# A change to a kernel

A Trainium2 kernel in raw Bass. Each change is traced through the code before it is run; then its result is given, and at the end why.

## The inputs

From the reference program:

~~~python
kernel_name = 'mk_decoder_preln_d4_seqx_r8_2d96be'
~~~

The reference program's inputs, by name, type and shape:

~~~text
x: float32 [4, 256, 256]
ctx_1024: float32 [4, 256, 128]
L0_attn_Wq: float32 [256, 256]
L0_attn_bq: float32 [256]
L0_attn_Wk: float32 [64, 256]
L0_attn_bk: float32 [64]
L0_attn_Wv: float32 [64, 256]
L0_attn_bv: float32 [64]
L0_attn_Wo: float32 [256, 256]
L0_attn_bo: float32 [256]
L0_xattn_in_proj_w: float32 [256, 128]
L0_xattn_conv_w: float32 [256, 1, 4]
L0_xattn_conv_b: float32 [256]
L0_xattn_x_proj_w: float32 [40, 256]
L0_xattn_dt_proj_w: float32 [256, 8]
L0_xattn_dt_proj_b: float32 [256]
L0_xattn_A_log: float32 [256, 16]
L0_xattn_D: float32 [256]
L0_ffn_ln1_w: float32 [256]
L0_ffn_wq: float32 [256, 2048]
L0_ffn_wk: float32 [256, 512]
L0_ffn_wv: float32 [256, 512]
L0_ffn_wo: float32 [2048, 256]
L0_ffn_ln2_w: float32 [256]
L0_ffn_gate_w: float32 [256, 8]
L0_ffn_w1: float32 [8, 256, 1024]
L0_ffn_w2: float32 [8, 1024, 256]
L0_ffn_w3: float32 [8, 256, 1024]
L1_attn_Wq: float32 [256, 256]
L1_attn_bq: float32 [256]
L1_attn_Wk: float32 [256, 256]
L1_attn_bk: float32 [256]
L1_attn_Wv: float32 [256, 256]
L1_attn_bv: float32 [256]
L1_attn_convq_w: float32 [256, 1, 3]
L1_attn_convq_b: float32 [256]
L1_attn_convk_w: float32 [256, 1, 3]
L1_attn_convk_b: float32 [256]
L1_attn_ssm_kernel: float32 [256, 256]
L1_attn_D_skip: float32 [256]
L1_attn_Wo: float32 [256, 256]
L1_attn_bo: float32 [256]
L1_xattn_in_proj_w: float32 [256, 128]
L1_xattn_conv_w: float32 [256, 4]
L1_xattn_conv_b: float32 [256]
L1_xattn_x_proj_w: float32 [40, 256]
L1_xattn_dt_proj_w: float32 [256, 8]
L1_xattn_dt_proj_b: float32 [256]
L1_xattn_A_log: float32 [256, 16]
L1_xattn_D: float32 [256]
L1_ffn_w_gating: float32 [2, 256, 1024]
L1_ffn_w_linear: float32 [1024, 256]
L2_attn_wq: float32 [512, 256]
L2_attn_wk: float32 [128, 256]
L2_attn_wv: float32 [64, 256]
L2_attn_wo: float32 [256, 256]
L2_attn_lambda_q1: float32 [8]
L2_attn_lambda_k1: float32 [8]
L2_attn_lambda_q2: float32 [8]
L2_attn_lambda_k2: float32 [8]
L2_xattn_Wq: float32 [256, 2048]
L2_xattn_Wk: float32 [128, 2048]
L2_xattn_Wv: float32 [128, 2048]
L2_xattn_Wo: float32 [2048, 256]
L2_xattn_gq: float32 [128]
L2_xattn_gk: float32 [128]
L2_ffn_ln1_w: float32 [256]
L2_ffn_ln2_w: float32 [256]
L2_ffn_kv_d_w: float32 [256, 64]
L2_ffn_q_d_w: float32 [256, 64]
L2_ffn_k_u_w: float32 [64, 128]
L2_ffn_v_u_w: float32 [64, 256]
L2_ffn_q_u_w: float32 [64, 128]
L2_ffn_rope_k_w: float32 [256, 128]
L2_ffn_rope_q_w: float32 [64, 128]
L2_ffn_o_w: float32 [256, 256]
L2_ffn_sh_gate: float32 [256, 128]
L2_ffn_sh_up: float32 [256, 128]
L2_ffn_sh_down: float32 [128, 256]
L2_ffn_r_gate: float32 [7, 256, 128]
L2_ffn_r_up: float32 [7, 256, 128]
L2_ffn_r_down: float32 [7, 128, 256]
L2_ffn_router_w: float32 [256, 7]
L2_ffn_router_b: float32 [7]
L3_attn_q_w: float32 [256, 256]
L3_attn_k_w: float32 [16, 256]
L3_attn_v_w: float32 [16, 256]
L3_attn_o_w: float32 [256, 256]
L3_xattn_Wq: float32 [128, 128]
L3_xattn_bq: float32 [128]
L3_xattn_Wk: float32 [128, 128]
L3_xattn_bk: float32 [128]
L3_ffn_gate_w: float32 [256, 768]
L3_ffn_up_w: float32 [256, 768]
L3_ffn_down_w: float32 [768, 256]
L3_ffn_gate_scale: float32 [768]
L3_ffn_up_scale: float32 [768]
L3_ffn_down_scale: float32 [256]
~~~

## The kernel

This version passes the check below. Parts that the changes do not touch are left out, as marked.

~~~python
import math
from contextlib import ExitStack
import numpy as np
import concourse.bass as bass
from concourse import mybir
F32 = mybir.dt.float32
F32R = mybir.dt.float32r
BF16 = mybir.dt.bfloat16
U32 = mybir.dt.uint32
I32 = mybir.dt.int32
ALU = mybir.AluOpType
ACT = mybir.ActivationFunctionType
AX = mybir.AxisListType
P = 128
NB = 4
S = 256
D = 256
# ... lines 18 to 24 left out
def nc_constants():
# ... lines 26 to 32 left out
    half = 1.0 / 10000.0 ** (np.arange(0, 8, 2, dtype=np.float32) / 8)
    ang = (np.arange(S, dtype=np.float32)[:, None] * half[None, :].astype(np.float32)).astype(np.float32)
# ... lines 35 to 46 left out
LAYOUT = {
    "l0a": [("wqkv", P, (2, 384)), ("wo", P, (2, 256)), ("bqkv", 1, (384,)), ("bo", 1, (256,))],
    "ssm": [("inp", P, (256,)), ("cw", P, (2, 4)), ("cb", P, (2,)), ("xw", P, (2, 40)), ("dtw", 8, (256,)), ("dtb", P, (2,)), ("alog", P, (2, 16)), ("dsk", P, (2,))],
# ... lines 50 to 64 left out
def pack_inputs(inp):
# ... lines 66 to 79 left out
    def ssm(p):
        return pk("ssm", dict(inp=g[p + "in_proj_w"].T, cw=kt(g[p + "conv_w"].reshape(256, 4)), cb=col(g[p + "conv_b"]),
                              xw=kt(g[p + "x_proj_w"].T), dtw=g[p + "dt_proj_w"].T,
                              dtb=col(g[p + "dt_proj_b"]), alog=kt(g[p + "A_log"]), dsk=col(g[p + "D"])))
# ... lines 84 to 136 left out
    def tick(self):
        self.sent += self.step
        return self.h, self.step
    def __call__(self, n):
        return self.h, self.base + n * self.step
    def now(self):
        return self.h, self.sent
class Kern:
# ... lines 145 to 155 left out
        self.cos = self.kf[:, 128:144].rearrange("p (q d) -> p q d", q=2)
        self.sin = self.kf[:, 144:160].rearrange("p (q d) -> p q d", q=2)
        self.ones = self.kf[:, 160:288]
        self.rank = self.kf[:, 288:352].rearrange("p (t e) -> p t e", t=NT)
        self.identb = self.kb[:, 0:128]
        self.mask_qk = self.kb[:, 128:256]
        self.mask_kq = self.kb[:, 256:384]
        self.onesb = self.kb[:, 384:512]
        self.ident_swap = self.kb[:, 512:640]
        self.mask_swap = self.kb[:, 640:768]
        self.w = {}
        self.scratch = {n: nc.dram_tensor("scratch_" + n, (NBLK * BLOCK, D), F32, kind="Internal").ap() for n in ("rows", "results")}
        self.bc_rows = nc.dram_tensor("scratch_bc", (32, TOK), F32, kind="Internal").ap()
    def sig(self, name, step=1):
        if name not in self.sigs:
            self.sigs[name] = Sig(self.nc, self.ctx, name, step)
        return self.sigs[name]
    def warm(self, bank, n):
        for _ in range(n):
            self.pe.matmul(bank, self.identb, self.kb[:, 0:512], start=True, stop=True)
    def barrier(self):
        self.nc.all_engine_barrier()
        for s in self.sigs.values():
            s.base = s.sent
    def buffers(self, cx, tag):
        def sb(name, shape, dt=F32):
            return cx.enter_context(self.nc.sbuf_tensor(tag + name, shape, dt))
        return sb
    def load(self, name, dst, src):
        self.sp.dma_start(dst, src).then_inc(*self.sig("ld_" + name, 16).tick())
    def loaded(self, name):
        return self.sigs["ld_" + name].now()
    def weights(self, stage, kind, dst=None, cx=None):
        total = sum(int(np.prod(s)) for _, _, s in LAYOUT[kind])
        t = dst if dst is not None else (cx or self.ctx).enter_context(self.nc.sbuf_tensor("w_" + stage, [P, total], F32))
        self.load(stage, t[:, 0:total], self.dram["w_" + stage])
        at, views = 0, {}
        for name, rows, shape in LAYOUT[kind]:
            n = int(np.prod(shape))
            v = t[0:rows, at:at + n]
            if len(shape) == 2:
                v = v.rearrange("p (a b) -> p a b", a=shape[0])
            views[name] = v
            at += n
        self.w[stage] = views
def start(k, cx):
    k.sel = k.buffers(cx, "")("sel", [P, 16, P], BF16)
    k.load("x", k.x[:, :, :], k.dram["x"])
    k.load("kf", k.kf[:, :], k.dram["k_f32"])
    k.load("ctx", k.ctxT[:, :], k.dram["ctxT"])
    k.weights("l0x", "ssm", cx=cx)
    k.weights("l0a", "l0a", cx=cx)
# ... lines 208 to 214 stand in the diff
    dve.wait_ge(*k.loaded("kf"))
    dve.tensor_copy(k.kb[:, 0:128], k.ident)
    dve.tensor_copy(k.kb[:, 128:384], k.kf[:, 368:624])
    dve.memset(k.kb[:, 384:512], 1.0)
    dve.tensor_copy(k.kb[:, 512:768], k.kf[:, 624:880])
    pool.wait_ge(*k.loaded("kf"))
    pool.tensor_copy(k.sel[:, :, :], k.kf[:, 352:368].unsqueeze(2).to_broadcast([P, 16, P]))
    dve.wait_ge(*k.loaded("x"))
class Norm:
    def __init__(self, k, cx, tag, dst, src):
        sb = k.buffers(cx, tag)
        self.k, self.dst, self.src = k, dst, src
        self.st, self.mv, self.r = sb("st", [P, NT, 6]), sb("mv", [P, NT, 2]), sb("r", [P, NT])
    def dve(self, rms, nth=1, half=False):
        k, dve, v = self.k, self.k.dve, self.k.sig("v")
        st, mv, r, dst, src = self.st, self.mv, self.r, self.dst, self.src
        ms, sq, xn = k.sig("mean_square"), k.sig("root"), k.sig("normed")
        for i in range(NT):
            dve.bn_stats(st[:, i, :], src[:, i, :]).then_inc(*v.tick())
        dve.wait_ge(*v.now())
        for i in range(NT):
            dve.bn_aggr(mv[:, i, :], st[:, i, :]).then_inc(*v.tick())
        dve.wait_ge(*v.now())
        if rms:
            dve.tensor_tensor(r[:, :], mv[:, :, 0], mv[:, :, 0], ALU.mult).then_inc(*v.tick())
            dve.wait_ge(*v.now())
            dve.tensor_tensor(r[:, :], r[:, :], mv[:, :, 1], ALU.add).then_inc(*v.tick())
            dve.wait_ge(*v.now())
            dve.tensor_scalar(r[:, :], r[:, :], EPS, None, ALU.add).then_inc(*ms.tick())
        else:
            dve.tensor_scalar(r[:, :], mv[:, :, 1], EPS, None, ALU.add).then_inc(*ms.tick())
        dve.wait_ge(*sq(nth))
        dve.reciprocal(r[:, :], r[:, :]).then_inc(*v.tick())
        dve.wait_ge(*v.now())
        if half:
            dve.tensor_scalar(r[:, :], r[:, :], 0.5, None, ALU.mult).then_inc(*v.tick())
            dve.wait_ge(*v.now())
        for i in range(NT):
            if rms:
                dve.tensor_scalar(dst[:, i, :], src[:, i, :], r[:, i:i + 1], None, ALU.mult).then_inc(*xn.tick())
            else:
                dve.tensor_scalar(dst[:, i, :], src[:, i, :], mv[:, i, 0:1], r[:, i:i + 1],
                                  ALU.subtract, ALU.mult).then_inc(*xn.tick())
    def act(self, nth=1):
        self.k.act.wait_ge(*self.k.sig("mean_square")(nth))
        self.k.act.activation(self.r[:, :], self.r[:, :], ACT.Sqrt).then_inc(*self.k.sig("root").tick())
QUARTERS = ((0, 0), (0, 4), (1, 0), (1, 4))
class Turned:
    def __init__(self, k, dst, src, scale=None):
        self.k, self.dst, self.src, self.scale = k, dst, src, scale
    def pe(self, ready):
        k, tp = self.k, self.k.sig("turned")
# ... lines 267 to 294 left out
def rope_dve(k, s, o, heads, half, off=0):
    dve, v = k.dve, k.sig("v")
    def tab(t, lo, n):
        return t[:, half, lo:lo + n].unsqueeze(1).to_broadcast([P, heads, n])
# ... lines 299 to 332 left out
class Scan:
    def __init__(self, k, cx, tag, wname):
        sb = k.buffers(cx, tag)
        self.k, self.tag, self.wname = k, tag, wname
        self.dt, self.du, self.y = sb("dt", [P, 2, NB, S]), sb("du", [P, 2, NB, S]), sb("y", [P, 2, NB, S])
        self.An = sb("A", [P, 2, 16])
        self.bs = [sb("bst", [P, NB, S], BF16), sb("cst", [P, NB, S], BF16)]
    def prepare(self):
        k, tag, N, PAD = self.k, self.tag, 16, 3
        pe, act, dve, pool = k.pe, k.act, k.dve, k.pool
        w, dt, du, y, An, bs = k.w[self.wname], self.dt, self.du, self.y, self.An, self.bs
        v, pv = k.sig("v"), k.sig("pool_chain")
        cleared, in_ps, in_sb = k.sig("cleared"), k.sig("inner_ps"), k.sig("inner_sb")
        conv, ex, u_ok = k.sig("conv"), k.sig("conv_act"), k.sig("u_ready")
        low_ps, low_sb, bc_ps, bc_out = k.sig("low_ps"), k.sig("low_sb"), k.sig("bc_ps"), k.sig("bc_out")
        dt_ps, dt_in, dt_ln = k.sig("dt_ps"), k.sig("dt_in"), k.sig("dt_ln")
        with ExitStack() as cx:
            sb = k.buffers(cx, tag)
            u, xp = sb("u", [P, 2, NB, S]), sb("xp", [P, 2, NB, PAD + S])
            t1, t2 = sb("t1", [P, 2, NB, S]), sb("t2", [P, 2, NB, S])
            wr, low = sb("wr", [P, 2, 2, 96]), sb("low", [8, TOK])
            uf = u[:, :, :, :].rearrange("p c b s -> p c (b s)")
            halves = (slice(0, HALF), slice(HALF, TOK))
            BC = [(hf, z) for hf in range(2) for z in range(2)]
            def at_pool():
                pool.wait_ge(*k.loaded(self.wname))
                pool.memset(xp[:, :, :, 0:PAD], 0.0).then_inc(*cleared.tick())
                pool.memset(bs[0][:, :, :], 0.0).then_inc(*cleared.tick())
                pool.memset(bs[1][:, :, :], 0.0).then_inc(*cleared.tick())
                pool.memset(wr[:, :, :, :], 0.0).then_inc(*pv.tick())
                pool.wait_ge(*pv.now())
                for r in range(3):
                    pool.tensor_copy(wr[:, :, 0, 32 * r:32 * r + N], w["xw"][:, :, 8:24]).then_inc(*cleared.tick())
                    pool.tensor_copy(wr[:, :, 1, 32 * r:32 * r + N], w["xw"][:, :, 24:40]).then_inc(*cleared.tick())
            def at_pe():
                pe.wait_ge(*k.loaded(self.wname))
                pe.wait_ge(*k.loaded("ctx"))
                for d in range(2):
                    for hf in range(2):
                        pe.matmul(k.ps[:, 2 * d + hf, :], w["inp"][:, d * P:(d + 1) * P], k.ctxT[:, halves[hf]],
                                  start=True, stop=True).then_inc(*in_ps.tick())
                pe.wait_ge(*u_ok(2))
                pe.wait_ge(*cleared(9))
                for hf in range(2):
                    for c in range(2):
                        last = pe.matmul(k.ps[0:8, 4 + hf, :], w["xw"][:, c, 0:8], uf[:, c, halves[hf]], start=c == 0, stop=c == 1)
                    last.then_inc(*low_ps.tick())
                for i, (hf, z) in enumerate(BC):
                    for c in range(2):
                        last = pe.matmul(k.ps[0:96, (6 + i) % 8, :], wr[:, c, z, :], uf[:, c, halves[hf]], start=c == 0, stop=c == 1)
                    last.then_inc(*bc_ps.tick())
                for d in range(2):
                    for hf in range(2):
                        pe.wait_ge(*low_sb(hf + 1))
                        pe.matmul(k.ps[:, 2 + 2 * d + hf, :], w["dtw"][:, d * P:(d + 1) * P], low[:, halves[hf]],
# ... lines 388 to 394 stand in the diff
                        act.copy(xp[:, d, 2 * hf:2 * hf + 2, PAD:PAD + S],
                                 k.ps[:, 2 * d + hf, :].rearrange("p (b s) -> p b s", s=S)).then_inc(*in_sb.tick())
                for d in range(2):
                    act.wait_ge(*conv(d + 1))
                    act.activation(t2[:, d], t1[:, d], ACT.Exp, scale=-1.0).then_inc(*ex.tick())
                for hf in range(2):
                    act.wait_ge(*low_ps(hf + 1))
                    act.copy(low[:, halves[hf]], k.ps[0:8, 4 + hf, :]).then_inc(*low_sb.tick())
                ac = k.sig("a_chain")
                for d in range(2):
                    for hf in range(2):
                        x = dt[:, d].rearrange("p b s -> p (b s)")[:, halves[hf]]
                        tf = xp[:, d].rearrange("p b s -> p (b s)")[:, halves[hf]]
                        act.wait_ge(*dt_in(2 * d + hf + 1))
                        act.activation(x, tf, ACT.Abs).then_inc(*ac.tick())
                        act.wait_ge(*ac.now())
                        act.activation(x, x, ACT.Exp, scale=-1.0).then_inc(*ac.tick())
# ... lines 412 to 418 stand in the diff
                    dve.wait_ge(*in_sb(2 * d + 2))
                    dve.tensor_scalar(t1[:, d], xp[:, d, :, PAD:PAD + S], w["cw"][:, d, 3:4], w["cb"][:, d:d + 1], ALU.mult, ALU.add).then_inc(*v.tick())
                    for j in range(3):
                        dve.wait_ge(*v.now())
                        dve.scalar_tensor_tensor(t1[:, d], xp[:, d, :, j:j + S], w["cw"][:, d, j:j + 1], t1[:, d],
                                                 ALU.mult, ALU.add).then_inc(*(v if j < 2 else conv).tick())
                for d in range(2):
                    dve.wait_ge(*ex(d + 1))
                    dve.tensor_scalar(t2[:, d], t2[:, d], 1.0, None, ALU.add).then_inc(*v.tick())
                    dve.wait_ge(*v.now())
                    dve.reciprocal(t2[:, d], t2[:, d]).then_inc(*v.tick())
                    dve.wait_ge(*v.now())
                    dve.tensor_tensor(u[:, d], t1[:, d], t2[:, d], ALU.mult).then_inc(*u_ok.tick())
                dve.wait_ge(*u_ok(2))
                for i, (hf, z) in enumerate(BC):
                    ps = k.ps[0:96, (6 + i) % 8, :]
                    hb, mb = t1[0:96, z, 0, :].bitcast(BF16), t1[0:96, z, 1, :].bitcast(BF16)
                    r1 = t2[0:96, z, 0:2, :].rearrange("p a b -> p (a b)")
                    out = bs[z][:, :, :].rearrange("p b s -> p (b s)")[:, halves[hf]]
                    dve.wait_ge(*bc_ps(i + 1))
                    dve.tensor_copy(hb, ps).then_inc(*v.tick())
                    dve.wait_ge(*v.now())
                    dve.tensor_tensor(r1, ps, hb, ALU.subtract).then_inc(*v.tick())
                    dve.tensor_copy(out[0:16], hb[0:16])
                    dve.wait_ge(*v.now())
                    dve.tensor_copy(mb, r1).then_inc(*v.tick())
                    dve.wait_ge(*v.now())
                    dve.tensor_copy(out[32:48], mb[32:48])
                    dve.tensor_tensor(r1, r1, mb, ALU.subtract).then_inc(*v.tick())
                    dve.wait_ge(*v.now())
                    dve.tensor_copy(out[64:80], r1[64:80]).then_inc(*bc_out.tick())
                    dve.wait_ge(*bc_out(i + 1))
                for d in range(2):
                    dve.tensor_scalar(y[:, d], u[:, d], w["dsk"][:, d:d + 1], None, ALU.mult)
                    for hf in range(2):
                        tf = xp[:, d].rearrange("p b s -> p (b s)")[:, halves[hf]]
                        dve.wait_ge(*dt_ps(2 * d + hf + 1))
                        dve.tensor_scalar(tf, k.ps[:, 2 + 2 * d + hf, :], w["dtb"][:, d:d + 1], None, ALU.add).then_inc(*dt_in.tick())
                for d in range(2):
                    for hf in range(2):
                        x = dt[:, d].rearrange("p b s -> p (b s)")[:, halves[hf]]
                        tf = xp[:, d].rearrange("p b s -> p (b s)")[:, halves[hf]]
                        dve.wait_ge(*dt_ln(2 * d + hf + 1))
                        dve.scalar_tensor_tensor(x, tf, 0.0, x, ALU.max, ALU.add).then_inc(*v.tick())
                    dve.wait_ge(*v.now())
                    dve.tensor_tensor(du[:, d], dt[:, d], u[:, d], ALU.mult).then_inc(*v.tick())
            at_pool()
            at_pe()
            at_act()
            at_dve()
            k.barrier()
    def steps(self, cx, banks):
        k, sb = self.k, self.k.buffers(cx, self.tag)
        self.b_bank, self.c_bank, self.one = banks[0], banks[-1], len(banks) == 1
        self.dA, self.dBu, self.h, self.hc = (sb(n, [P, 2, 2, S]) for n in ("dA", "dBu", "h", "hc"))
        self.b_ps, self.c_ps, self.decay = k.sig("scan_b"), k.sig("scan_c"), k.sig("scan_decay")
        self.drive, self.state, self.seen, self.summed = k.sig("scan_drive"), k.sig("scan_state"), k.sig("scan_seen"), k.sig("scan_sum")
        k.dve.memset(self.dA[:, :, :, 0:1], 0.0).then_inc(*k.sig("v").tick())
        k.act.wait_ge(*k.sig("v").now())
    def row(self, t, d):
        return t[:, d].rearrange("p b s -> p (b s)")
    def pe_b(self, i):
        k, n, hf = self.k, i // 2, i % 2
        if i:
            k.pe.wait_ge(*self.drive(2 * i))
            if self.one:
                k.pe.wait_ge(*self.seen(2 * i))
        k.pe.matmul(self.b_bank, self.sel_row(n), self.bs[0][:, 2 * hf:2 * hf + 2, :].rearrange("p b s -> p (b s)"),
                    start=True, stop=True).then_inc(*self.b_ps.tick())
    def pe_c(self, i):
        k, n, hf = self.k, i // 2, i % 2
        if self.one:
            k.pe.wait_ge(*self.drive(2 * i + 2))
        elif i:
            k.pe.wait_ge(*self.seen(2 * i))
# ... lines 494 to 497 left out
    def act(self, i):
        k, n, bb = self.k, i // 2, slice(2 * (i % 2), 2 * (i % 2) + 2)
        for d in range(2):
            if i:
                k.act.wait_ge(*self.state(2 * (i - 1) + d + 1))
            k.act.activation(self.dA[:, d, :, 1:S], self.dt[:, d, bb, 1:S], ACT.Exp, scale=self.An[:, d, n:n + 1]).then_inc(*self.decay.tick())
    def dve_drive(self, i):
        k, bb = self.k, slice(2 * (i % 2), 2 * (i % 2) + 2)
        k.dve.wait_ge(*self.b_ps(i + 1))
        for d in range(2):
            k.dve.tensor_tensor(self.row(self.dBu, d), self.du[:, d, bb].rearrange("p b s -> p (b s)"), self.b_bank, ALU.mult).then_inc(*self.drive.tick())
    def dve_scan(self, i):
        k = self.k
        for d in range(2):
            k.dve.wait_ge(*self.decay(2 * i + d + 1))
            k.dve.wait_ge(*self.drive(2 * i + d + 1))
            k.dve.tensor_tensor_scan(self.row(self.h, d), self.row(self.dA, d), self.row(self.dBu, d), 0.0, ALU.mult, ALU.add).then_inc(*self.state.tick())
    def dve_seen(self, i):
        k = self.k
        k.dve.wait_ge(*self.c_ps(i + 1))
        for d in range(2):
            if i:
                k.dve.wait_ge(*self.summed(2 * (i - 1) + d + 1))
            k.dve.wait_ge(*self.state(2 * i + d + 1))
            k.dve.tensor_tensor(self.row(self.hc, d), self.row(self.h, d), self.c_bank, ALU.mult).then_inc(*self.seen.tick())
    def pool(self, i):
        k, bb = self.k, slice(2 * (i % 2), 2 * (i % 2) + 2)
        for d in range(2):
            yd = self.y[:, d, bb].rearrange("p b s -> p (b s)")
            k.pool.wait_ge(*self.seen(2 * i + d + 1))
            if i > 1:
                k.pool.wait_ge(*self.summed(2 * (i - 2) + d + 1))
            k.pool.tensor_tensor(yd, yd, self.row(self.hc, d), ALU.add).then_inc(*self.summed.tick())
def finish(k, tag, y):
    pe, act, dve, ps = k.pe, k.act, k.dve, k.ps
    halved, tanh, gated, back, v = k.sig("normed"), k.sig("gate"), k.sig("gated"), k.sig("scan_back"), k.sig("v")
    with ExitStack() as cx:
        sb = k.buffers(cx, tag)
        z, g = sb("z", [P, NT, D]), sb("g", [P, NT, D])
        norm = Norm(k, cx, tag, z, k.x)
        def at_act():
            norm.act()
            for b in range(NB):
                act.wait_ge(*halved(2 * b + 2))
                act.activation(g[:, 2 * b:2 * b + 2, :], z[:, 2 * b:2 * b + 2, :], ACT.Tanh).then_inc(*tanh.tick())
        def at_dve():
            norm.dve(False, half=True)
            for b in range(NB):
                gb, zb = g[:, 2 * b:2 * b + 2, :], z[:, 2 * b:2 * b + 2, :]
                dve.wait_ge(*tanh(b + 1))
                dve.scalar_tensor_tensor(gb, gb, 1.0, zb, ALU.add, ALU.mult).then_inc(*v.tick())
            dve.wait_ge(*v.now())
            for b in range(NB):
                dve.tensor_tensor(y[:, :, b, :], y[:, :, b, :], g[:, 2 * b:2 * b + 2, :], ALU.mult).then_inc(*gated.tick())
            for b in range(NB):
                xv = k.x[:, 2 * b:2 * b + 2, :].rearrange("p a b -> p (a b)")
                dve.wait_ge(*back(b + 1))
                dve.tensor_tensor(xv, xv, ps[:, b, :], ALU.add)
        def at_pe():
            for b in range(NB):
                pe.wait_ge(*gated(b + 1))
                for lt in range(2):
                    for d in range(2):
                        last = pe.transpose(ps[:, b, (lt * 2 + d) * P:(lt * 2 + d + 1) * P], y[:, d, b, lt * P:(lt + 1) * P], k.ident)
                last.then_inc(*back.tick())
        at_act()
        at_dve()
        at_pe()
        k.barrier()
class Ssm:
    STEPS, RING = 32, 3
    def __init__(self, k, cx, tag, wname):
        sb = k.buffers(cx, tag)
        self.k, self.tag, self.wname, self.w = k, tag, wname, k.w[wname]
        self.dt, self.du, self.y = sb("dt", [P, 2, NB, S]), sb("du", [P, 2, NB, S]), sb("y", [P, 2, NB, S])
        self.An, self.low = sb("A", [P, 2, 16]), sb("low", [40, TOK])
        self.cleared, self.in_ps, self.in_sb = k.sig("cleared"), k.sig("inner_ps"), k.sig("inner_sb")
# ... lines 575 to 581 stand in the diff
        self.cwh, self.cbh = sb("cwh", [P, 2, 4]), sb("cbh", [P, 2])
    def pool_pads(self):
        self.k.pool.memset(self.xp[:, :, :, 0:3], 0.0).then_inc(*self.cleared.tick())
    def pe_inner(self, banks):
        k, w = self.k, self.w
        k.pe.wait_ge(*k.loaded(self.wname))
        k.pe.wait_ge(*k.loaded("ctx"))
        for d in range(2):
            for hf in range(2):
                k.pe.matmul(banks[2 * d + hf], w["inp"][:, d * P:(d + 1) * P], k.ctxT[:, hf * HALF:(hf + 1) * HALF],
                            start=True, stop=True).then_inc(*self.in_ps.tick())
    def act_inner(self, banks):
        k = self.k
        for d in range(2):
            for hf in range(2):
                k.act.wait_ge(*self.in_ps(2 * d + hf + 1))
                k.act.copy(self.xp[:, d, 2 * hf:2 * hf + 2, 3:3 + S], banks[2 * d + hf].rearrange("p (b s) -> p b s", s=S)).then_inc(*self.in_sb.tick())
    def dve_conv(self):
        k, w, v, dve = self.k, self.w, self.k.sig("v"), self.k.dve
        dve.wait_ge(*k.loaded(self.wname))
        dve.tensor_scalar(self.cwh[:, :, :], w["cw"], 0.5, None, ALU.mult).then_inc(*v.tick())
        dve.tensor_scalar(self.cbh[:, :], w["cb"], 0.5, None, ALU.mult).then_inc(*v.tick())
        dve.wait_ge(*v.now())
        dve.wait_ge(*self.cleared(1))
        for d in range(2):
            dve.wait_ge(*self.in_sb(2 * d + 2))
            dve.tensor_scalar(self.u[:, d], self.xp[:, d, :, 3:3 + S], self.cwh[:, d, 3:4], self.cbh[:, d:d + 1], ALU.mult, ALU.add).then_inc(*v.tick())
        for j in range(3):
            at = v.sent
            for d in range(2):
                dve.wait_ge(v.h, at - 1 + d)
                dve.scalar_tensor_tensor(self.u[:, d], self.xp[:, d, :, j:j + S], self.cwh[:, d, j:j + 1], self.u[:, d],
                                         ALU.mult, ALU.add).then_inc(*(v if j < 2 else self.conv).tick())
    def act_tanh(self):
        for d in range(2):
            self.k.act.wait_ge(*self.conv(d + 1))
            self.k.act.activation(self.th[:, d], self.u[:, d], ACT.Tanh).then_inc(*self.tanh.tick())
    def dve_u(self):
        for d in range(2):
            self.k.dve.wait_ge(*self.tanh(d + 1))
            self.k.dve.scalar_tensor_tensor(self.u[:, d], self.th[:, d], 1.0, self.u[:, d], ALU.add, ALU.mult).then_inc(*self.u_ok.tick())
    def pe_low(self, banks):
        k, uf = self.k, self.u[:, :, :, :].rearrange("p c b s -> p c (b s)")
        k.pe.wait_ge(*self.u_ok(2))
        for hf in range(2):
            for c in range(2):
                last = k.pe.matmul(banks[hf][0:40, :], self.w["xw"][:, c, :], uf[:, c, hf * HALF:(hf + 1) * HALF], start=c == 0, stop=c == 1)
            last.then_inc(*self.low_ps.tick())
    def act_low(self, banks):
        for hf in range(2):
            self.k.act.wait_ge(*self.low_ps(hf + 1))
            self.k.act.copy(self.low[:, hf * HALF:(hf + 1) * HALF], banks[hf][0:40, :]).then_inc(*self.low_sb.tick())
    def sp_rows(self):
        self.k.sp.wait_ge(*self.low_sb(2))
        self.k.sp.dma_start(self.k.bc_rows, self.low[8:40, :]).then_inc(*self.bc_out.tick())
    def pe_dt(self, banks):
        for d in range(2):
            for hf in range(2):
                self.k.pe.wait_ge(*self.low_sb(hf + 1))
                last = self.k.pe.matmul(banks[d][:, hf, :], self.w["dtw"][:, d * P:(d + 1) * P], self.low[0:8, hf * HALF:(hf + 1) * HALF],
                                        start=True, stop=True)
            last.then_inc(*self.dt_ps.tick())
    def dve_dt(self, banks):
        for d in range(2):
            t = self.th[:, d].rearrange("p (h b) s -> p h (b s)", h=2)
            self.k.dve.wait_ge(*self.dt_ps(d + 1))
            self.k.dve.tensor_scalar(t, banks[d], self.w["dtb"][:, d:d + 1], None, ALU.add).then_inc(*self.dt_in.tick())
    def act_dt(self):
        act, ac = self.k.act, self.k.sig("a_chain")
        at = ac.sent
        for d in range(2):
            act.wait_ge(*self.dt_in(d + 1))
            act.activation(self.dt[:, d], self.th[:, d], ACT.Abs).then_inc(*ac.tick())
        for d in range(2):
            act.wait_ge(ac.h, at + d + 1)
            act.activation(self.dt[:, d], self.dt[:, d], ACT.Exp, scale=-1.0).then_inc(*ac.tick())
        for d in range(2):
            act.wait_ge(ac.h, at + d + 3)
            act.activation(self.dt[:, d], self.dt[:, d], ACT.Ln, bias=1.0).then_inc(*self.dt_ln.tick())
    def dve_du(self):
        dve, v = self.k.dve, self.k.sig("v")
        at = v.sent
        for d in range(2):
            dve.wait_ge(*self.dt_ln(d + 1))
            dve.scalar_tensor_tensor(self.dt[:, d], self.th[:, d], 0.0, self.dt[:, d], ALU.max, ALU.add).then_inc(*v.tick())
        for d in range(2):
            dve.wait_ge(v.h, at + d + 1)
            dve.tensor_tensor(self.du[:, d], self.dt[:, d], self.u[:, d], ALU.mult).then_inc(*v.tick())
    def dve_y(self):
        for d in range(2):
            self.k.dve.wait_ge(*self.u_ok(d + 1))
            self.k.dve.tensor_scalar(self.y[:, d], self.u[:, d], self.w["dsk"][:, d:d + 1], None, ALU.mult)
    def act_a(self):
        self.k.act.wait_ge(*self.k.loaded(self.wname))
        self.k.act.activation(self.An[:, :, :], self.w["alog"], ACT.Exp).then_inc(*self.a_exp.tick())
    def dve_a(self):
        self.k.dve.wait_ge(*self.a_exp(1))
        self.k.dve.tensor_scalar(self.An[:, :, :], self.An[:, :, :], -1.0, None, ALU.mult)
    def steps(self, cx):
        k, sb = self.k, self.k.buffers(cx, self.tag)
        self.bc = sb("bc", [P, self.RING, 2, HALF])
# ... lines 683 to 689 stand in the diff
        return t.rearrange("p b s -> p (b s)")
    def half(self, i):
        return slice(2 * (i % 2), 2 * (i % 2) + 2)
    def sp(self, g):
        k, (i, r) = self.k, (g // 3 + 2, g % 3)
        for i in ([0, 1] if g == 0 else [i] if r == 2 and i < self.STEPS else []):
            n, hf = i // 2, i % 2
            if i == 0:
                k.sp.wait_ge(*self.bc_out.now())
            if i >= self.RING:
                k.sp.wait_ge(*self.drive(2 * (i - self.RING) + 2))
                k.sp.wait_ge(*self.seen(2 * (i - self.RING) + 2))
            src = k.bc_rows.rearrange("(z n) t -> n z t", z=2)[n:n + 1, :, hf * HALF:(hf + 1) * HALF]
            k.sp.dma_start(self.bc[:, i % self.RING, :, :], src.to_broadcast([P, 2, HALF])).then_inc(*self.fetched[i % self.RING].tick())
    def act(self, g):
        k, (i, r) = self.k, divmod(g, 3)
        if r == 0 and i < self.STEPS:
            for d in range(2):
                if i >= 2:
                    k.act.wait_ge(*self.state(2 * (i - 2) + d + 1))
                k.act.activation(self.dA[:, i % 2, d, :, 1:S], self.dt[:, d, self.half(i), 1:S], ACT.Exp,
                                 scale=self.An[:, d, i // 2:i // 2 + 1]).then_inc(*self.decay.tick())
    def dve(self, g):
        k, (i, r) = self.k, (g // 3 - 1, g % 3)
        if r == 0 and 0 <= i < self.STEPS:
            for d in range(2):
                k.dve.wait_ge(*self.decay(2 * i + d + 1))
                k.dve.wait_ge(*self.drive(2 * i + d + 1))
                if i:
                    k.dve.wait_ge(*self.seen(2 * (i - 1) + d + 1))
                k.dve.tensor_tensor_scan(self.row(self.h[:, d]), self.row(self.dA[:, i % 2, d]), self.row(self.dBu[:, i % 2, d]), 0.0,
                                         ALU.mult, ALU.add).then_inc(*self.state.tick())
        if r == 1 and 0 <= i < self.STEPS:
# ... lines 723 to 729 stand in the diff
        if r == 0 and i < self.STEPS:
            k.pool.wait_ge(*self.fetched[i % self.RING](i // self.RING + 1))
            for d in range(2):
                if i >= 2:
                    k.pool.wait_ge(*self.state(2 * (i - 2) + d + 1))
                k.pool.tensor_tensor(self.row(self.dBu[:, i % 2, d]), self.row(self.du[:, d, self.half(i)]), self.bc[:, i % self.RING, 0, :],
# ... lines 736 to 747 stand in the diff
        self.R = 32 if 3 * hd + 2 <= 32 else 64
        self.PAR = P // self.R
        self.NJ = H // self.PAR
        self.KS = max(KV, self.PAR)
        self.KJ = self.KS // self.PAR
        self.shared = self.KJ < self.NJ
        self.octets = [(m, half) for m in range(self.NJ // 4) for half in range(self.PAR // 2)]
        self.parts = [(0, 0), (0, 1), (1, None)] if causal else [(0, 0), (0, 1), (1, 0), (1, 1)]
        self.units = [(j, half) for j in range(self.NJ) for half in range(self.PAR // 2)]
    def rows(self, par, n):
        return slice(self.R * par, self.R * par + n)
    def kj(self, j):
        return j * self.KJ // self.NJ
    def value(self, j, par):
        return self.kj(j) * self.PAR + par if self.KV >= self.PAR else 0
def small_attention(k, tag, hs, q, kk, vv, o, scan=None):
    pe, act, dve, pool, sp, ps = k.pe, k.act, k.dve, k.pool, k.sp, k.ps
    hd, R, PAR, NJ, KJ, KS, NB2, causal = hs.hd, hs.R, hs.PAR, hs.NJ, hs.KJ, hs.KS, hs.NB2, hs.causal
    H, K, NO, SPO, NU, NB_ = hs.H, 3 * hs.hd, len(hs.octets), len(hs.parts), len(hs.units), 3 if hs.causal else 2
    NC, LEAD = NO * SPO, 3 if PAR == 4 else 2
    scale = 1.0 / math.sqrt(hd)
    turns = [("k", x, min(4, KJ - x)) for x in range(0, KJ, 4)] + [("q", x, 4) for x in range(0, NJ, 4)]
    NT_ = len(turns)
    cleared, hi_ok, lo_ok, dup_ok = k.sig("cleared"), k.sig("head_hi"), k.sig("head_lo"), k.sig("spread")
    turned, t_sb = k.sig("stack_turned"), k.sig("stack_act")
    unit_ps, unit_max, joined, max_turned, max_taken = k.sig("unit_ps"), k.sig("unit_max"), k.sig("max_joined"), k.sig("max_turned"), k.sig("max_taken")
    rows = k.sig("max_rows", 16)
    scored, weighed, product, copied, backed, normed = k.sig("scored"), k.sig("weighed"), k.sig("product"), k.sig("out_copied"), k.sig("out_back"), k.sig("out_normed")
    vc = k.sig("v")
    def turns_at(s):
        return [i for i in range(NT_) if min(LEAD + i * max(1, (NC - 1 - LEAD) // NT_), NC - 1) == s]
    def units_at(s):
        return [u for u in range(NU) if u * (NC - 2) // NU == s]
    def octet_at(n, lag):
        O, r = divmod(n - lag - SPO, SPO)
        return [O] if r == 0 and 0 <= O < NB2 * NO else []
    STEPS = [divmod(i, NC) for i in range((NB2 + 2) * NC + LEAD)]
    TAIL = range(NB2 * NC, NB2 * NC + 4)
    uses, place = [], {}
    for it, s in [divmod(i, NC) for i in range((NB2 + 2) * NC + LEAD + 4)]:
        n = (it - 2) * NC + s - LEAD
        if it < NB2:
            uses += [("turn", it, i) for i in turns_at(s)]
        if 0 <= it - 1 < NB2:
            uses += [("unit", it - 1, u) for u in units_at(s)] + ([("rows", it - 1, 0)] if s == NC - 2 else [])
        uses += [("weigh", O, 0) for O in octet_at(n, 1)] + [("back", O, 0) for O in octet_at(n, 2)]
    for i, u in enumerate(uses):
        place[u] = i
    def ring(*u):
        return ps[:, 2 * (place[u] % 2):2 * (place[u] % 2) + 2, :]
    def ring_free(*u):
        if place[u] < 2:
# ... lines 800 to 808 left out
    with ExitStack() as cx:
# ... lines 810 to 820 left out
        def at_pe():
# ... lines 822 to 833 left out
            def unit(b, u):
                z, (j, half) = b % 3, hs.units[u]
# ... lines 836 to 839 left out
                for qt in range(2):
                    w = P if causal and qt == 0 else S
                    at = qt * (P if causal else S)
                    for a in range(2):
                        r = hs.rows(2 * half + a, K)
# ... lines 845 to 861 left out
            def score(n):
                b, x = n // NC, n % NC
                z, (m, half), (kt, p) = b % 3, hs.octets[x // SPO], hs.parts[x % SPO]
# ... lines 865 to 871 left out
                for i in range(0, len(js), step):
                    for a in range(2):
                        r, bank = hs.rows(2 * half + a, K + 2), ps[:, 4 + 2 * (n % 2) + a, :]
# ... lines 875 to 881 left out
            def weigh(O):
                b, (m, half) = O // NO, hs.octets[O % NO]
# ... lines 884 to 886 left out
                for a in range(2):
                    for kt in range(2):
                        q0 = P if causal and kt else 0
                        for g in range(4):
                            last = pe.matmul(banks[32 * g:32 * g + 32, a, q0:S], vv[:, hs.values(b, kt), hs.value(4 * m + g, 2 * half + a), :],
# ... lines 892 to 901 left out
            for it, s in STEPS:
# ... lines 903 to 924 left out
        def at_act():
# ... lines 926 to 941 left out
            def exponent(n):
# ... lines 943 to 947 left out
                if p is None:
                    act.activation(PT[:, O % 2, :, 1, :, P:S], banks.rearrange("p a (j s) -> p a j s", s=P), ACT.Exp, scale=scale).then_inc(*weighed.tick())
                else:
                    act.activation(PT[:, O % 2, :, kt, 2 * p:2 * p + 2, :].rearrange("p a j s -> p a (j s)"), banks, ACT.Exp, scale=scale).then_inc(*weighed.tick())
# ... lines 952 to 957 left out
            for it, s in STEPS:
# ... lines 959 to 973 left out
        def at_dve():
# ... lines 975 to 978 left out
            def largest(b, u):
                j, half = hs.units[u]
# ... lines 981 to 984 left out
                dve.tensor_reduce(M[:, 2 * half:2 * half + 2, j, :], src.rearrange("p a (c n) -> p a c n", c=NB_), AX.X, ALU.max).then_inc(*unit_max.tick())
# ... lines 986 to 996 left out
            def normalise(O):
                b, (m, half) = O // NO, hs.octets[O % NO]
# ... lines 999 to 1004 left out
                for qt in range(2):
                    out = o[:, 2 * b + qt, :].rearrange("p (j a d) -> p a j d", a=PAR, d=hd)[:, 2 * half:2 * half + 2, 4 * m:4 * m + 4, :]
# ... lines 1007 to 1010 left out
            for it, s in STEPS:
# ... lines 1012 to 1028 left out
        def at_pool():
            for it, s in STEPS:
# ... lines 1031 to 1036 left out
        def at_sp():
            for it, s in STEPS:
# ... lines 1039 to 1194 left out
def l0f_attention(k, h, xT):
# ... lines 1196 to 1212 left out
    STEPS = range(-8, N + 11)
    uses, place = [], {}
    for n in STEPS:
# ... lines 1216 to 1231 left out
    with ExitStack() as cx:
# ... lines 1233 to 1239 left out
        def at_pe():
# ... lines 1241 to 1312 left out
            for n in STEPS:
# ... lines 1314 to 1323 left out
        def at_act():
            def exponent(u):
# ... lines 1326 to 1328 left out
                for a in range(2):
                    for qt in range(2):
                        r = slice(0, P) if qt == 0 else slice(P, 384)
                        last = act.activation(pr[:, u % 3, a, r], ps[:, 2 * (u % 2) + a, r], ACT.Exp, scale=scale,
# ... lines 1333 to 1364 left out
            for n in STEPS:
# ... lines 1366 to 1376 left out
        def at_dve():
# ... lines 1378 to 1409 left out
            for n in STEPS:
# ... lines 1411 to 1458 left out
class Slots:
# ... lines 1460 to 1464 left out
        self.before, self.again, self.limit, self.block = sb("before", [P, P]), sb("again", [P, 8, NT]), sb("limit", [P, 4]), sb("block", [P, NBLK])
# ... lines 1466 to 1468 left out
    def pool_constants(self):
        pool, made = self.k.pool, self.k.sig("tables")
# ... lines 1471 to 1486 left out
    def dve(self, pr):
# ... lines 1488 to 1508 left out
        dve.wait_ge(*k.sig("tables")(3))
# ... lines 1510 to 1533 left out
def l0f_router(k, h, xT, xn, slots):
# ... lines 1535 to 1537 left out
    with ExitStack() as cx:
# ... lines 1539 to 1549 left out
        def at_act():
# ... lines 1551 to 1553 left out
            act.activation(pr[:, :, :], pr[:, :, :], ACT.Exp).then_inc(*ex.tick())
# ... lines 1555 to 1923 left out
        self.k, self.M, self.I = k, M, I
# ... lines 1925 to 1937 left out
        k, M, I, v = self.k, self.M[:, slot, :], self.I[:, slot, :], self.k.sig("v")
# ... lines 1939 to 1947 left out
        k, M, I = self.k, self.M[:, slot, :], self.I[:, slot, :]
# ... lines 1949 to 1952 left out
        k, M, I = self.k, self.M[:, slot, :], self.I[:, slot, :]
# ... lines 1954 to 1957 left out
        k, M, I = self.k, self.M[:, slot, :], self.I[:, slot, :]
        k.pool.wait_ge(*k.sig("quant_round")(n + 1))
        k.pool.tensor_tensor(dst, I, M, ALU.subtract).then_inc(*k.sig("quant_done").tick())
def quantise_weights(k, quant, w8, raw, n):
# ... lines 1962 to 1969 left out
    def at_dve():
        for i in range(C + 1):
# ... lines 1972 to 1974 left out
            if i:
                quant.dve_round(col(raw, i - 1), (i - 1) % 3, i - 1, mine(i - 1), sum(not mine(x) for x in range(i)))
# ... lines 1977 to 1985 left out
def l1_ffn(k):
# ... lines 1987 to 1991 left out
    with ExitStack() as cx:
# ... lines 1993 to 1996 left out
        M, I, act8 = sb("M", [P, 3, HALF]), sb("I", [P, 3, HALF]), sb("act8", [P, 2, 8, HALF], BF16)
# ... lines 1998 to 2018 left out
        N = 16
# ... lines 2020 to 2071 left out
        def at_dve():
# ... lines 2073 to 2087 left out
            for n in range(N + 1):
# ... lines 2089 to 2091 left out
                if n:
                    quant.dve_over(af[:, (n - 1) % 3, :], (n - 1) % 3, n - 1, mine(n - 1))
                    quant.dve_round(af[:, (n - 1) % 3, :], (n - 1) % 3, n - 1, mine(n - 1), sum(not mine(x) for x in range(n)))
# ... lines 2095 to 2113 left out
def l2_attention(k):
# ... lines 2115 to 2119 left out
    with ExitStack() as cx:
# ... lines 2121 to 2123 left out
        with ExitStack() as c2:
# ... lines 2125 to 2141 left out
            def at_act():
# ... lines 2143 to 2153 left out
                act.activation(l2[:, :], l2[:, :], ACT.Exp).then_inc(*lam_ex.tick())
# ... lines 2155 to 2189 left out
def l2_cross(k):
# ... lines 2191 to 2206 left out
    STEPS = [(b, s) for b in range(NB + 1) for s in range(H)]
    uses = [u for b, s in STEPS if b < NB for u in pieces(b, s)]
# ... lines 2209 to 2222 left out
    with ExitStack() as cx:
# ... lines 2224 to 2244 left out
        def at_pe():
# ... lines 2246 to 2319 left out
            for it, s in STEPS + [(NB + 1, s) for s in range(4)]:
# ... lines 2321 to 2332 left out
        def at_act():
            def exponent(n):
# ... lines 2335 to 2338 left out
                for qt in range(2):
                    act.activation(pr[:, n % 3, qt, :], ps[:, n % 2, qt * S:(qt + 1) * S], ACT.Exp, scale=rs[:, b % 2, 1, qt, h:h + 1],
# ... lines 2341 to 2362 left out
            for it, s in STEPS + [(NB + 1, s) for s in range(4)]:
# ... lines 2364 to 2376 left out
        def at_dve():
# ... lines 2378 to 2429 left out
            for it, s in STEPS + [(NB + 1, s) for s in range(4)]:
# ... lines 2431 to 2456 left out
        def at_pool():
# ... lines 2458 to 2466 left out
            for it, s in STEPS:
# ... lines 2468 to 2565 left out
def l2f_router(k, h, xT, pr, cw):
# ... lines 2567 to 2569 left out
    with ExitStack() as cx:
# ... lines 2571 to 2578 left out
        def at_act():
# ... lines 2580 to 2582 left out
            act.activation(p7, ps[:, 4, 0:64].rearrange("p (t e) -> p t e", e=8)[:, :, 0:7], ACT.Exp, scale=-1.0).then_inc(*ex.tick())
# ... lines 2584 to 2598 left out
def l2f_experts(k, h, xT, cw):
# ... lines 2600 to 2603 left out
    with ExitStack() as cx:
# ... lines 2605 to 2635 left out
        def at_act():
            for n in range(2 * NE):
# ... lines 2638 to 2640 left out
                act.activation(sg[:, n % 2, :], ps[:, (2 * n) % 6, :], ACT.Exp, scale=-1.0).then_inc(*ex.tick())
# ... lines 2642 to 2717 left out
def l3_cross(k):
# ... lines 2719 to 2722 left out
    with ExitStack() as cx:
# ... lines 2724 to 2751 left out
        def at_act():
# ... lines 2753 to 2757 left out
            for t in range(NT):
                act.wait_ge(*neg(t + 1))
                act.activation(at[:, t, :], ps[:, (4 + t) % 8, 0:S], ACT.Exp, bias=mx[:, t:t + 1], accum_out=sm[:, t:t + 1]).then_inc(*ex.tick())
# ... lines 2761 to 2789 left out
def l3_ffn(k):
# ... lines 2791 to 2794 left out
    with ExitStack() as cx:
# ... lines 2796 to 2800 left out
        M, I, sdb = sb("M", [P, 3, HALF]), sb("I", [P, 3, HALF]), sb("sdb", [P, D])
# ... lines 2802 to 2819 left out
        N = 2 * F
# ... lines 2821 to 2843 left out
        def at_act():
            for n in range(N):
# ... lines 2846 to 2851 left out
                act.activation(s, g, ACT.Exp, scale=-1.0).then_inc(*ex.tick())
# ... lines 2853 to 2923 left out
~~~

## The check

Each version is built for the chip and then run in the instruction-level simulator with its race detector on. The run must end, and the outputs must be finite and agree with the reference within bounds. A version can fail by a data race, a semaphore race, a deadlock, NaN or inf, wrong values, a read of memory that it has not written, or a refusal by the build. The simulator fills memory that was never written with NaN and refuses most reads of bytes that still belong to an earlier tile.

## Change 1, to the kernel above

~~~diff
--- before.py
+++ after.py
@@ -208,7 +208,7 @@
     k.weights("l1x", "ssm", cx=cx)
     k.weights("l0f", "l0f", cx=cx)
     dve, pool = k.dve, k.pool
-    zero, zeroed = k.buffers(cx, "")("zero", [P, D]), k.sig("zeroed")
+    zero, zeroed = k.buffers(cx, "")("zero", [P, D]), k.sig("tables")
     pool.memset(zero[:, :], 0.0).then_inc(*zeroed.tick())
     k.sp.wait_ge(*zeroed.now())
     k.load("clear", k.scratch["rows"].rearrange("(q p) d -> p q d", p=P), zero[:, :].unsqueeze(1).to_broadcast([P, NBLK * BLOCK // P, D]))
@@ -388,7 +388,7 @@
                                   start=True, stop=True).then_inc(*dt_ps.tick())
             def at_act():
                 act.wait_ge(*k.loaded(self.wname))
-                act.activation(An[:, :, :], w["alog"], ACT.Exp).then_inc(*k.sig("a_exp").tick())
+                act.activation(An[:, :, :], w["alog"], ACT.Exp).then_inc(*k.sig("a_chain").tick())
                 for d in range(2):
                     for hf in range(2):
                         act.wait_ge(*in_ps(2 * d + hf + 1))
@@ -412,7 +412,7 @@
                         act.wait_ge(*ac.now())
                         act.activation(x, x, ACT.Ln, bias=1.0).then_inc(*dt_ln.tick())
             def at_dve():
-                dve.wait_ge(*k.sig("a_exp")(1))
+                dve.wait_ge(*k.sig("a_chain")(1))
                 dve.tensor_scalar(An[:, :, :], An[:, :, :], -1.0, None, ALU.mult).then_inc(*v.tick())
                 dve.wait_ge(*cleared(9))
                 for d in range(2):
@@ -575,7 +575,7 @@
         self.conv, self.tanh, self.u_ok = k.sig("conv"), k.sig("conv_act"), k.sig("u_ready")
         self.low_ps, self.low_sb, self.bc_out = k.sig("low_ps"), k.sig("low_sb"), k.sig("blk0", 16)
         self.dt_ps, self.dt_in, self.dt_ln = k.sig("dt_ps"), k.sig("dt_in"), k.sig("dt_ln")
-        self.a_exp = k.sig("a_exp")
+        self.a_exp = k.sig("a_chain")
     def buffers(self, cx):
         sb = self.k.buffers(cx, self.tag)
         self.xp, self.u, self.th = sb("xp", [P, 2, NB, 3 + S]), sb("u", [P, 2, NB, S]), sb("th", [P, 2, NB, S])
@@ -683,7 +683,8 @@
         self.dA, self.dBu, self.hc = (sb(n, [P, 2, 2, 2, S]) for n in ("dA", "dBu", "hc"))
         self.h = sb("h", [P, 2, 2, S])
         self.fetched = [k.sig(f"scan_rows{i}", 16) for i in range(self.RING)]
-        self.decay, self.drive, self.state, self.seen, self.summed = (k.sig("scan_" + n) for n in ("decay", "drive", "state", "seen", "sum"))
+        self.decay, self.drive, self.state, self.seen = (k.sig("scan_" + n) for n in ("decay", "drive", "state", "seen"))
+        self.summed = [k.sig(f"scan_added{i}", 16) for i in range(2)]
         k.dve.memset(self.dA[:, :, :, :, 0:1], 0.0).then_inc(*k.sig("v").tick())
         k.act.wait_ge(*k.sig("v").now())
     def row(self, t):
@@ -723,7 +724,7 @@
             for d in range(2):
                 k.dve.wait_ge(*self.state(2 * i + d + 1))
                 if i >= 2:
-                    k.dve.wait_ge(*self.summed(2 * (i - 2) + d + 1))
+                    k.dve.wait_ge(*self.summed[i % 2](i // 2))
                 k.dve.tensor_tensor(self.row(self.hc[:, i % 2, d]), self.row(self.h[:, d]), self.bc[:, i % self.RING, 1, :], ALU.mult).then_inc(*self.seen.tick())
     def pool(self, g):
         k, (i, r) = self.k, divmod(g, 3)
@@ -736,12 +737,14 @@
                                      ALU.mult).then_inc(*self.drive.tick())
         i -= 1
         if r == 2 and 0 <= i < self.STEPS:
-            for d in range(2):
-                yd = self.row(self.y[:, d, self.half(i)])
-                k.pool.wait_ge(*self.seen(2 * i + d + 1))
-                if i >= 2:
-                    k.pool.wait_ge(*self.summed(2 * (i - 2) + d + 1))
-                k.pool.tensor_tensor(yd, yd, self.row(self.hc[:, i % 2, d]), ALU.add).then_inc(*self.summed.tick())
+            k.pool.wait_ge(*self.seen(2 * i + 2))
+            if i >= 2:
+                k.pool.wait_ge(*self.summed[i % 2](i // 2))
+            k.pool.dma_start(self.y[:, :, self.half(i)].rearrange("p d b s -> p d (b s)"), self.hc[:, i % 2].rearrange("p d b s -> p d (b s)"),
+                             accum_op=ALU.add).then_inc(*self.summed[i % 2].tick())
+            if i == self.STEPS - 1:
+                for s in self.summed:
+                    k.pool.wait_ge(*s.now())
 class Heads:
     def __init__(self, H, KV, hd, causal, batches, values):
         self.H, self.KV, self.hd, self.causal, self.NB2, self.values = H, KV, hd, causal, batches, values
~~~

### Trace

1. The hunks, in the diff's order.
 - `start`: the counter for the memset of `zero` becomes `k.sig("tables")` instead of `"zeroed"`.
 - `Scan.prepare.at_act`: the Exp that writes `An` ticks `"a_chain"` instead of `"a_exp"`.
 - `Scan.prepare.at_dve`: the wait before negating `An` moves to `"a_chain"`.
 - `Ssm.__init__`: `self.a_exp` is the `"a_chain"` counter.
 - `Ssm.steps`: `summed` becomes two counters of step 16, `scan_added0` and `scan_added1`.
 - `Ssm.dve`: the guard before writing `hc[:, i % 2, d]` waits on `self.summed[i % 2](i // 2)`.
 - `Ssm.pool`: two Pool adds per step into `y` become one accumulating DMA from `hc[:, i % 2]`, with two closing waits at i = 31.

2. `tables` in `start`. `pool.memset(zero...)` ticks it, so `sent` is 1. `k.sp.wait_ge(*zeroed.now())` waits for 1, and only that memset has raised the counter by then if `start` is its first user. `Slots.dve` waits `k.sig("tables")(3)`, which is base + 3. Would the new tick shift that count? `barrier` sets `s.base = s.sent`, so after any barrier base is 1, the three table ticks reach 4, and the wait asks for 4. Without a barrier between them, the wait would ask for 3 and pass one constant early. `Slots` belongs to the `l0f` router; `Scan.prepare` and `finish` both end in `k.barrier()`. The top-level sequence is left out, so this rests on one of those stages standing in between.

3. `a_chain` in `Scan.prepare`. Take base B. The Exp on `An` raises it to B+1, and DVE waits `k.sig("a_chain")(1)`, which is B+1. The first Abs raises it to B+2, and `act.wait_ge(*ac.now())` asks for B+2; Exp takes B+3 with its own wait; Ln ticks `dt_ln`. After four rounds `sent` is B+9. Can an Abs satisfy the DVE wait in place of the `An` Exp? Abs needs `dt_in`, which DVE gives only after its `An` wait, and all increments come from ACT, whose queue the Trainium skill's page on TensorE calls strict FIFO. The wait identifies the Exp. Closed.

4. `a_chain` in `Ssm`. `act_dt` records `at = ac.sent` and waits `at + d + 1` and `at + d + 3`, so an earlier tick by `act_a` shifts its numbers consistently. With `act_a` first: Exp gives B+1, the Abs pair B+2 and B+3, and waits of at+1 = B+2 and at+2 = B+3 match. `dve_a` waits B+1. What if `act_a` is issued after `act_dt`? Then the first Abs makes B+1, and `dve_a` could negate `An` before the Exp has written it. The call sites are left out, so the order cannot be settled here. In the printed `Scan` the same Exp is the first ACT instruction. `act_a` needs only the loaded weights, which allows an early place. This stays an open risk.

5. Legality of the DMA. It is issued by `k.pool`, and the Trainium skill's page on DMA says accumulation belongs to the GpSimd queue. `hc` and `y` are both F32 in SBUF, so there is no cast. `self.y[:, :, self.half(i)]` has shape [128, 2, 2, 256]; b steps by 256 and s by 1, so `(b s)` merges to 512 elements, giving [128, 2, 512]. `self.hc[:, i % 2]` drops the slot dimension of [P, 2, 2, 2, 256] and also merges to [128, 2, 512]. Partitions are dimension 0 on both sides, no element is named twice, and each run is 2048 bytes. The d and (b s) orders agree with the removed adds.

6. Counts. Pool's first accumulation is i = 0 at g = 5: wait `seen(2)`, issue, counter 0 at 16. i = 1 uses counter 1. At i = 2, DVE waits `summed[0](1)`, which is base + 16: DMA 0 finished reading `hc` slot 0. At i = 17 it waits `summed[1](8)`, base + 128, covering i = 1, 3, ..., 15, eight transfers. At i = 31 it waits `summed[1](15)`, covering i up to 29. `i // 2` is exactly the number of earlier transfers on that slot.

7. Could a partial count pass a wait? The same page warns against two DMAs in flight on one semaphore. Before issuing i, Pool waits `summed[i % 2](i // 2)`, so transfer i - 2 has given its whole 16 before i starts. Each counter has at most one transfer in flight.

8. Accumulation into `y`. The page also warns that an accumulate's read and later write are not held together. `half(i)` is batches 0:2 for even i and 2:4 for odd i. Transfers i and i + 1 may overlap in time but touch disjoint bytes; i and i - 2 touch the same bytes, and the wait of step 7 separates them. The parity of half and counter is the same. Closed.

9. Producers of the DMA operands. `k.pool.wait_ge(*self.seen(2 * i + 2))` covers both d products, since DVE ticks them in order. The initial `y` comes from `dve_y` with no tick of its own; is it ordered with a DMA? It precedes the products on DVE's strict FIFO, whose later `seen` increments fire on completion, and Pool waits for those before issuing. The initial value therefore rests on that `seen` wait, provided `dve_y` is called before the scan; its call is left out.

10. Progress. Pool for step i needs `seen(2i+2)`; DVE gives it at g = 3(i+1)+1, Pool asks at g = 3(i+1)+2. DVE needs transfer i - 2, already issued one round earlier. The drive product for i + 1 sits in Pool's r = 0 slot, before this wait. No cycle appears.

11. The end. At i = 31 Pool waits `s.now()` on both: sixteen ticks each, base + 256, covering transfers 30 and 31. `finish` reads `y` in its `gated` products. Pool's arrival at a barrier between scan and `finish` then implies all sums landed. Both counters live in `k.sigs`, so a second `Ssm` starts from a fresh base.

12. Left-over users. `Scan` keeps its own `"scan_sum"` with the old interface and its own methods. No printed line reads an `Ssm` object's `summed` as a single counter. Two names, `zeroed` and `a_exp`, vanish against two added, so the number of semaphores does not grow.

13. Weighing. The riskiest new access is the read-and-write of `y` by the accumulating DMA, closed by `k.pool.wait_ge(*self.summed[i % 2](i // 2))` and the final pair of waits. The remaining doubts are the unseen place of `act_a` relative to `act_dt`, which would show as a race on `An`, and the barrier before `Slots`. The printed lines show no fault, so the forecast is that it passes.

Verdict before the run: it passes the check (chance of passing: 72 in 100).

### Result

The version passed the check. It also gave the right result on a Trainium2 chip.

## Why change 1 passed

A near version failed with a semaphore race:

~~~text
SemaphoreRace: DVE (I-1871) waits for semaphore $141 s_scan_added >= 16, which can be met by Pool (I-2550) (incremented it to 16) and also by Pool (I-2557) (incremented it to 32): on hardware the wait may pass after either.
~~~

From that version to this one (the hunks that bear on the fault; 3 others are left out):

~~~diff
--- before.py
+++ after.py
@@ -685,5 +685,5 @@
         self.fetched = [k.sig(f"scan_rows{i}", 16) for i in range(self.RING)]
         self.decay, self.drive, self.state, self.seen = (k.sig("scan_" + n) for n in ("decay", "drive", "state", "seen"))
-        self.summed = k.sig("scan_added", 16)
+        self.summed = [k.sig(f"scan_added{i}", 16) for i in range(2)]
         k.dve.memset(self.dA[:, :, :, :, 0:1], 0.0).then_inc(*k.sig("v").tick())
         k.act.wait_ge(*k.sig("v").now())
@@ -725,5 +725,5 @@
                 k.dve.wait_ge(*self.state(2 * i + d + 1))
                 if i >= 2:
-                    k.dve.wait_ge(*self.summed(i - 1))
+                    k.dve.wait_ge(*self.summed[i % 2](i // 2))
                 k.dve.tensor_tensor(self.row(self.hc[:, i % 2, d]), self.row(self.h[:, d]), self.bc[:, i % self.RING, 1, :], ALU.mult).then_inc(*self.seen.tick())
     def pool(self, g):
@@ -740,7 +740,10 @@
             k.pool.wait_ge(*self.seen(2 * i + 2))
             if i >= 2:
-                k.pool.wait_ge(*self.summed(i - 1))
+                k.pool.wait_ge(*self.summed[i % 2](i // 2))
             k.pool.dma_start(self.y[:, :, self.half(i)].rearrange("p d b s -> p d (b s)"), self.hc[:, i % 2].rearrange("p d b s -> p d (b s)"),
-                             accum_op=ALU.add).then_inc(*self.summed.tick())
+                             accum_op=ALU.add).then_inc(*self.summed[i % 2].tick())
+            if i == self.STEPS - 1:
+                for s in self.summed:
+                    k.pool.wait_ge(*s.now())
 class Heads:
     def __init__(self, H, KV, hd, causal, batches, values):
~~~

The riskiest place is the completion count of the accumulating DMA. Up to two transfers are in flight, because step i waits only for transfer i - 2. The skill page on DMA engines says each of 16 engines posts its own +1, so two DMAs sharing one semaphore can fill each other's count.

The near version had one counter, `k.sig("scan_added", 16)`, with waits `self.summed(i - 1)`. At i = 2 DVE waits for 16 before rewriting `hc` slot 0. The message names I-2550 and I-2557 as both able to meet it: likely transfers 0 and 1, since they bring the count to 16 and 32.

Here `self.summed = [k.sig(f"scan_added{i}", 16) for i in range(2)]` gives each parity its own counter, and Pool's `k.pool.wait_ge(*self.summed[i % 2](i // 2))` stands before the next issue on it. One transfer per counter is in flight, so a full count means that transfer has landed. The same wait orders accumulates on the same `y` half; neighbouring steps touch different halves. At i = 31 `k.pool.wait_ge(*s.now())` on both covers transfers 30 and 31. The closing waits without the split were not run. The deciding rule comes from the skill page and the message together.

The trace in hindsight. The forecast was right. Step 7 decided it: each counter has at most one transfer in flight, exactly what the near version lacked; step 8 supplied the disjoint halves of `y`. The counts hold: `summed[1](8)` at i = 17 covers eight transfers, `summed[1](15)` at i = 31 covers fifteen, and the final wait is base + 256. One detail of step 10 is false, without effect: transfer i - 2 is issued at g = 3(i-1)+2 and DVE waits for it at g = 3(i+1)+1, so by g // 3 it is issued two rounds earlier, not one; the conclusion that no cycle appears stands. Steps 2, 4, 9 and 11 leaned on left-out calls: the barrier before `Slots`, the place of `act_a`, the call of `dve_y`, and the barrier before `finish`. The pass shows no fault from them in the simulator, and the chip run gave the right result; neither run shows the hidden order itself.

To carry over. When engine adds become DMAs that may overlap, give each in-flight slot its own semaphore, check that the wait before each issue covers the previous DMA on that semaphore, and find the wait that covers the last transfers.
